# Extending the full-fp32 start-up path from three matmul groups to five, with the surrounding start-up waits and weight splits rearranged

A Trainium2 kernel in raw Bass, reviewed for correctness before it was run.

## The reference

~~~python
import numpy as np
import jax
import jax.numpy as jnp
def _softmax(x, axis=-1):
    return jax.nn.softmax(x, axis=axis)
def _gelu(x):
    return jax.nn.gelu(x, approximate=True)
def _silu(x):
    return jax.nn.silu(x)
def _sigmoid(x):
    return jax.nn.sigmoid(x)
def _layernorm(x, axis=-1, eps=1e-05):
    m = jnp.mean(x, axis=axis, keepdims=True)
    v = jnp.var(x, axis=axis, keepdims=True)
    return (x - m) / jnp.sqrt(v + eps)
def _scatter_add(tgt, idx, src, axis=0):
    return tgt.at[idx].add(src)
def _segment_sum(src, seg, n):
    return jax.ops.segment_sum(src, seg, n)
kernel_name = 'mk_rec_standalone_d1_rec_r8_cf6735'
def setup_inputs(seed: int=0):
    np.random.seed(seed)
    _w = jnp.asarray
    def _rec_inputs():
        import jax
        import jax.numpy as jnp
        _rk = jax.random.key(seed)
        r_sparse_embed = -0.000928989 + 1.00043 * jax.random.normal(jax.random.fold_in(_rk, 1), (512, 32, 16), jnp.float32)
        return r_sparse_embed
    r_sparse_embed = _rec_inputs()
    def _L0_rec_setup():
        import jax, jax.numpy as jnp
        import numpy as np
        NUM_FIELD = 32
        EMBED_DIM = 16
        BATCH = 256
        def _cin(x0, conv_params, split_flags):
            B, _, D = x0.shape
            x = x0
            results = []
            for (W, b), split in zip(conv_params, split_flags):
                h = x.shape[1]
                z = jnp.einsum('bhd,bmd->bhmd', x, x0).reshape(B, h * x0.shape[1], D)
                xk = jax.nn.relu(jnp.einsum('oc,bcd->bod', W, z) + b[None, :, None])
                if split:
                    half = xk.shape[1] // 2
                    x, xk = (xk[:, :half], xk[:, half:])
                else:
                    x = xk
                results.append(xk)
            return jnp.sum(jnp.concatenate(results, axis=1), axis=2)
        key = jax.random.key(seed)
        ks = jax.random.split(key, 6)
        def xavier(k, shape):
            fan_in, fan_out = (shape[1], shape[0])
            lim = np.sqrt(6.0 / (fan_in + fan_out))
            return jax.random.uniform(k, shape, jnp.float32, -lim, lim)
        sparse_embed = jax.random.normal(ks[0], (BATCH, NUM_FIELD, EMBED_DIM), jnp.float32)
        W1 = xavier(ks[1], (128, NUM_FIELD * 32))
        W2 = xavier(ks[2], (128, NUM_FIELD * 64))
        W3 = xavier(ks[3], (128, NUM_FIELD * 64))
        Wo = jax.random.normal(ks[4], (1, 256), jnp.float32) * np.sqrt(2.0 / (256 + 1))
        return {'sparse_embed': sparse_embed, 'W1': W1, 'b1': jnp.zeros((128,), jnp.float32), 'W2': W2, 'b2': jnp.zeros((128,), jnp.float32), 'W3': W3, 'b3': jnp.zeros((128,), jnp.float32), 'Wo': Wo, 'bo': jnp.zeros((1,), jnp.float32)}
    _L0_rec_all = _L0_rec_setup()
    _L0_rec_in = {k: v for k, v in _L0_rec_all.items() if k in ('W1', 'b1', 'W2', 'b2', 'W3', 'b3', 'Wo', 'bo')}
    del _L0_rec_all
    return {'r_sparse_embed': r_sparse_embed, 'L0_rec_W1': _L0_rec_in['W1'], 'L0_rec_b1': _L0_rec_in['b1'], 'L0_rec_W2': _L0_rec_in['W2'], 'L0_rec_b2': _L0_rec_in['b2'], 'L0_rec_W3': _L0_rec_in['W3'], 'L0_rec_b3': _L0_rec_in['b3'], 'L0_rec_Wo': _L0_rec_in['Wo'], 'L0_rec_bo': _L0_rec_in['bo']}
def reference(r_sparse_embed, L0_rec_W1, L0_rec_b1, L0_rec_W2, L0_rec_b2, L0_rec_W3, L0_rec_b3, L0_rec_Wo, L0_rec_bo):
    import jax
    import jax.numpy as jnp
    def _L0_rec_ref(sparse_embed, W1, b1, W2, b2, W3, b3, Wo, bo):
        import jax, jax.numpy as jnp
        import numpy as np
        NUM_FIELD = 32
        EMBED_DIM = 16
        BATCH = 256
        def _cin(x0, conv_params, split_flags):
            B, _, D = x0.shape
            x = x0
            results = []
            for (W, b), split in zip(conv_params, split_flags):
                h = x.shape[1]
                z = jnp.einsum('bhd,bmd->bhmd', x, x0).reshape(B, h * x0.shape[1], D)
                xk = jax.nn.relu(jnp.einsum('oc,bcd->bod', W, z) + b[None, :, None])
                if split:
                    half = xk.shape[1] // 2
                    x, xk = (xk[:, :half], xk[:, half:])
                else:
                    x = xk
                results.append(xk)
            return jnp.sum(jnp.concatenate(results, axis=1), axis=2)
        pooled = _cin(sparse_embed, [(W1, b1), (W2, b2), (W3, b3)], [True, True, False])
        return pooled @ Wo.T + bo
    y = _L0_rec_ref(r_sparse_embed, L0_rec_W1, L0_rec_b1, L0_rec_W2, L0_rec_b2, L0_rec_W3, L0_rec_b3, L0_rec_Wo, L0_rec_bo)
    return y
_drawn_inputs = setup_inputs
def setup_inputs(seed=0):
    import zlib
    import numpy as np
    out = dict(_drawn_inputs(seed))
    spreads = {'L0_rec_b1': (0.0, 0.1), 'L0_rec_b2': (0.0, 0.1), 'L0_rec_b3': (0.0, 0.1)}
    factors = {}
    for name, (base, spread) in spreads.items():
        noise = np.random.default_rng([zlib.crc32(name.encode()), seed]).standard_normal(out[name].shape)
        drawn = base * np.exp(spread * noise) if base else spread * noise
        out[name] = jnp.asarray(drawn.astype(out[name].dtype))
    for name, factor in factors.items():
        out[name] = (out[name] * factor).astype(out[name].dtype)
    return out
~~~

## The kernel before

This version passed the check below.

~~~python
from contextlib import ExitStack
import concourse.bass as bass
from concourse import mybir
F32 = mybir.dt.float32
F32R = mybir.dt.float32r
ALU = mybir.AluOpType
ACT = mybir.ActivationFunctionType
AX_X = mybir.AxisListType.X
P = 128
Q = 32
D = 16
BATCH = 512
N = BATCH * D
CH = 512
NCHUNK = N // CH
SAMPLES = CH // D
EARLY = BATCH - SAMPLES
HALF = 64
X_HALF = {1: slice(0, HALF), 2: slice(HALF, P)}
RESULTS = {1: slice(HALF, P), 2: slice(0, HALF), 3: slice(0, P)}
GT = 4
RING = 3
SPLIT = {1: (2,), 2: (3, 3, 3, 3), 3: (3, 3, 3, 3)}
BY_DVE = {1: (1,), 2: (1, 0, 1, 0), 3: (1, 0, 1, 0)}
ZX_BANK = {0: 1, 1: 0, 3: 1, 5: 0, 7: 1}
X_TILE = {1: 2, 2: 3, 3: 3}
POOL_TILE = {1: 3, 2: 1, 3: 1}
QUARTER = {1: 1, 2: 0, 3: 0}
ROWS = 2 * Q
PARTS = 3
ZT = 4
GROUPS = {layer: len(s) for layer, s in SPLIT.items()}
PER_ITER = sum(GROUPS.values())
DVE_PER_ITER = sum(n for by_dve in BY_DVE.values() for n in by_dve)
FIRST = {1: 0, 2: GROUPS[1], 3: GROUPS[1] + GROUPS[2]}
NATIVE_GROUPS = 3
NATIVE_CUT = 2
BSLOTS = 3
XSLOTS = 2
NAT1 = GT - SPLIT[1][0]
XT = GT + 2
XQ = GT
XREP = GT + 1
LOOP = (4, NCHUNK - 2)
LAYERS = {1: (2, 1, 3), 2: (3, 1, 2)}
DIRECT = {2: (1, 1), 3: (1, 0)}
HALVED = 3
def tile_places(layer):
    native = [(g, t) for g, s in enumerate(SPLIT[layer]) for t in range(GT - s)]
    split = [(g, t) for g, s in enumerate(SPLIT[layer]) for t in range(GT - s, GT)]
    return native, split
def split_part(layer, part):
    if layer == 1:
        return slice(0, sum(SPLIT[1]))
    middle = sum(SPLIT[layer][:GROUPS[layer] // 2])
    return (slice(0, middle), slice(middle, sum(SPLIT[layer])))[part]
def layers_of(i):
    return [layer for layer in in_order(i) if exists(i - layer + 1)]
def in_order(i):
    return LAYERS.get(i, (1, 2, 3)) if isinstance(i, int) else (1, 2, 3)
def positions(i):
    return [FIRST[layer] + g for layer in in_order(i) for g in range(GROUPS[layer])]
def groups_before(i):
    if isinstance(i, int) and (i < 2 or i > NCHUNK):
        return sum(GROUPS[layer] for k in range(i) for layer in layers_of(k))
    return i * PER_ITER + (sum(GROUPS[layer] for k in range(2) for layer in layers_of(k)) - 2 * PER_ITER)
def dve_tiles_before(i):
    if isinstance(i, int) and (i < 2 or i > NCHUNK):
        return sum(by_dve for k in range(i) for *_, by_dve in dve_tiles(k))
    return i * DVE_PER_ITER + (sum(by_dve for k in range(2) for *_, by_dve in dve_tiles(k)) - 2 * DVE_PER_ITER)
def dve_tiles(i):
    order = [(layer, g) for layer in layers_of(i) for g in range(GROUPS[layer])]
    return [(layer, g, 0 if is_native(groups_before(i) + k) else BY_DVE[layer][g])
            for k, (layer, g) in enumerate(order)]
def groups_through(layer, c):
    i = c + layer - 1
    if isinstance(i, int):
        here = layers_of(i)
        return groups_before(i) + sum(GROUPS[k] for k in here[:here.index(layer) + 1])
    return groups_before(i) + FIRST[layer] + GROUPS[layer]
def is_native(q):
    return isinstance(q, int) and q < NATIVE_GROUPS
def i_is(i, number):
    return isinstance(i, int) and i == number
def exists(chunk):
    return not isinstance(chunk, int) or 0 <= chunk < NCHUNK
def steps(i):
    found, q, e = [], groups_before(i), dve_tiles_before(i)
    for layer, g, by_dve in dve_tiles(i):
        found.append((FIRST[layer] + g, layer, g, q + len(found), e))
        e = e + by_dve
    return found
def parts_of(layer, g):
    by_dve = BY_DVE[layer][g]
    return GT - SPLIT[layer][g], GT + QUARTER[layer] - by_dve, by_dve
def slot_of(i, k):
    return (groups_before(i) + k) % RING if isinstance(i, int) else k % RING
assert groups_before(2) % RING == 0 and PER_ITER % RING == 0
def iterate(engine, body, last):
    for i in range(LOOP[0]):
        body(i)
    with engine.Fori(LOOP[0], LOOP[1]) as i:
        body(i)
    for i in range(LOOP[1], last + 1):
        body(i)
def cin_kernel(nc, xt, pick, w1, w2, w3, cols, bo, out):
    with ExitStack() as ctx:
        def sb(name, shape, dt=F32):
            return ctx.enter_context(nc.sbuf_tensor(name, shape, dt))
        def sem(name):
            return ctx.enter_context(nc.semaphore(name))
        nat = {layer: len(tile_places(layer)[0]) for layer in (1, 2, 3)}
        spl = {layer: len(tile_places(layer)[1]) for layer in (1, 2, 3)}
        w1_sb = sb("w1_sb", [P, 2 * GT + 2, P])
        w_raw = {1: sb("w1_sum", [P, GT * GROUPS[1], P]), 2: sb("w2_raw", [P, GT * GROUPS[2], P]),
                 3: sb("w3_raw", [P, GT * GROUPS[3], P])}
        wh = {layer: sb(f"w{layer}_high", [P, spl[layer], P], F32R) for layer in (1, 2, 3)}
        wl = {layer: sb(f"w{layer}_low", [P, spl[layer], P], F32R) for layer in (1, 2, 3)}
        wq_raw = w1_sb[:, 2 * GT:, :]
        wq = sb("wq", [P, 2, P], F32R)
        cols_sb = sb("cols_sb", [P, 5])
        bo_sb = sb("bo_sb", [1, 1])
        shifted = sb("shifted", [P, XSLOTS * XT * CH])
        b_fac = sb("b_fac", [P, BSLOTS * 8 * CH])
        z = sb("z", [P, RING, ZT, CH])
        zh = sb("zh", [P, RING, PARTS, CH], F32R)
        zl = sb("zl", [P, RING, PARTS, CH], F32R)
        x_out = {layer: sb(f"x{layer}_sb", [P, CH]) for layer in (1, 2)}
        results12 = sb("results12", [P, CH])
        results3 = sb("results3", [P, CH])
        a_rep = {2: sb("a2_rep", [P, 2, CH]), 3: sb("a3_rep", [P, 2, CH])}
        z_fifth = results3
        pick_sb = w_raw[3][0:Q, 0:2 * GT, :]
        pooled12 = sb("pooled12", [P, BATCH + SAMPLES])
        pooled3 = sb("pooled3", [P, BATCH])
        terms = sb("terms", [P, EARLY])
        ones = sb("ones", [P, 1])
        out_sb = sb("out_sb", [1, BATCH])
        def psum(name, shape):
            return ctx.enter_context(nc.psum_tensor(name, shape, F32))
        x_ps = psum("x_ps", [P, CH])
        a_ps = psum("a_ps", [P, 2, CH])
        zx_ps = psum("zx_ps", [P, 2, CH])
        y_ps = {layer: psum(f"y{layer}_ps", [P, CH]) for layer in (1, 2, 3)}
        w1_loaded = sem("w1_loaded")
        w1_rest_loaded = sem("w1_rest_loaded")
        w_loaded = {2: (sem("w2_loaded"), sem("w2_rest_loaded")),
                    3: (sem("w3_loaded"), sem("w3_rest_loaded"))}
        cols_loaded = sem("cols_loaded")
        bo_loaded = sem("bo_loaded")
        w1_summed = sem("w1_summed")
        w1_rest_summed = sem("w1_rest_summed")
        w_rounded = {layer: sem(f"w{layer}_rounded") for layer in (1, 2, 3)}
        w_split = {layer: sem(f"w{layer}_split") for layer in (1, 2, 3)}
        wq_rounded = sem("wq_rounded")
        wq_made = sem("wq_made")
        x0_loaded = sem("x0_loaded")
        x_loaded = sem("x_loaded")
        fields_loaded = sem("fields_loaded")
        pick_loaded = sem("pick_loaded")
        b0_picked = sem("b0_picked")
        b0_made = sem("b0_made")
        b_half_loaded = {c: (sem(f"b{c}_loaded"), sem(f"b{c}_rest_loaded")) for c in range(1, HALVED)}
        b_loaded = sem("b_loaded")
        x_in_psum = sem("x_in_psum")
        a_spread = {2: (sem("a2_0_spread"), sem("a2_1_spread")),
                    3: (sem("a3_0_spread"), sem("a3_1_spread"))}
        a_in_psum = {2: (sem("a2_0_in_psum"), sem("a2_1_in_psum")),
                     3: (sem("a3_0_in_psum"), sem("a3_1_in_psum"))}
        z_native_ready = sem("z_native_ready")
        z_ready = sem("z_ready")
        zh_ready = sem("zh_ready")
        zl_ready = sem("zl_ready")
        zx_ready = sem("zx_ready")
        zxh_ready = sem("zxh_ready")
        zxl_ready = sem("zxl_ready")
        pick_banks = (zx_ps[:, 0, :], zx_ps[:, 1, :], x_ps[:], y_ps[3][:])
        z_fifth_ready = sem("z_fifth_ready")
        group_used = sem("group_used")
        x_ready = {layer: sem(f"x{layer}_ready") for layer in (1, 2)}
        results_ready = {layer: sem(f"results{layer}_ready") for layer in (1, 2, 3)}
        pooled12_done = sem("pooled12_done")
        pooled3_done = sem("pooled3_done")
        zeros_set = sem("zeros_set")
        ones_set = sem("ones_set")
        terms_made = sem("terms_made")
        last_begun = sem("last_begun")
        out_summed = sem("out_summed")
        out_ready = sem("out_ready")
        out_stored = sem("out_stored")
        LAST = (NCHUNK - 1) * ROWS * CH
        X_DMAS, B_DMAS, A_DMAS = 8, 4, (2, 3)
        def bank(layer, c):
            return y_ps[2] if layer == 3 and i_is(c, NCHUNK - 1) else y_ps[layer]
        block = ctx.enter_context(nc.Block())
        @block.sync
        def _(sp):
            def rows_of(c, first, partitions, tiles):
                run = bass.AP(xt.tensor, first * CH, partitions + tiles[:-1] + [[1, LAST + tiles[-1][1]]])
                n = bass.ds(c * (ROWS * CH), tiles[-1][1])
                return run[:, n] if len(tiles) == 1 else run[:, :, n]
            def load_x(c):
                if not isinstance(c, int) or c > 1:
                    sp.wait_ge(x_loaded, (c - 1) * (16 * X_DMAS))
                place = (c % XSLOTS) * (XT * CH)
                loaded = x0_loaded if i_is(c, 0) else x_loaded
                for r in range(P // Q):
                    sp.dma_start(shifted[Q * r:Q * r + Q, bass.ds(place, GT * CH)],
                                 rows_of(c, GT * r, [[CH, Q]], [[1, GT * CH]])).then_inc(loaded, 16)
                    if r > 0 or not i_is(c, 0):
                        load_ends(c, r, place, loaded)
            def load_ends(c, r, place, loaded):
                ends = shifted[Q * r:Q * r + Q, bass.ds(place + XQ * CH, 2 * CH)].rearrange("p (t n) -> p t n", t=2)
                sp.dma_start(ends, rows_of(c, Q // 2, [[CH, Q]], [[Q // 2 * CH, 2], [1, CH]])).then_inc(loaded, 16)
            def load_b(c, parts=None):
                if not isinstance(c, int) or c > HALVED:
                    sp.wait_ge(b_loaded, (c - HALVED) * (16 * B_DMAS))
                if not isinstance(c, int) or c >= BSLOTS:
                    sp.wait_ge(z_native_ready, groups_before(c))
                for j, end, loaded in parts or ((0, 8, b_loaded),):
                    size = (end - j) * CH
                    dst = b_fac[:, bass.ds((c % BSLOTS) * (8 * CH) + j * CH, size)]
                    for m in range(4):
                        sp.dma_start(dst[Q * m:Q * m + Q], rows_of(c, 8 * m + j, [[0, Q]], [[1, size]])
                                     ).then_inc(loaded, 16)
            def spread(layer, c, halves=(0, 1)):
                sp.wait_ge(x_ready[layer], c + 1)
                top = X_HALF[layer].start
                for k, to, rows, count in ((0, 0, 0, 2), (0, 2, 0, 2), (1, 1, 0, 2), (1, 3, 0, 1), (1, 0, 1, 1)):
                    if k in halves:
                        sp.dma_start(a_rep[layer + 1][Q * to:Q * (to + count), k, :],
                                     x_out[layer][top + Q * rows:top + Q * (rows + count), :]
                                     ).then_inc(a_spread[layer + 1][k], 16)
            def load_w(layer, w, part):
                middle = nat[layer] + split_part(layer, 0).stop
                tiles = slice(0, middle) if part == 0 else slice(middle, GT * GROUPS[layer])
                sp.dma_start(w_raw[layer][:, tiles, :], w[:, tiles, :]).then_inc(w_loaded[layer][part], 16)
            def load_b_half(c, j):
                load_b(c, ((4 * j, 4 * j + 4, b_half_loaded[c][j]),))
            load_ends(0, 0, 0, fields_loaded)
            sp.dma_start(pick_sb, pick).then_inc(pick_loaded, 16)
            load_x(0)
            sp.dma_start(w1_sb[:, 0:2 * NAT1], w1[:, 0:2 * NAT1]).then_inc(w1_loaded, 16)
            sp.dma_start(w1_sb[:, 2 * NAT1:], w1[:, 2 * NAT1:]).then_inc(w1_rest_loaded, 16)
            sp.dma_start(cols_sb[:], cols).then_inc(cols_loaded, 16)
            load_w(2, w2, 0)
            load_w(2, w2, 1)
            load_x(1)
            sp.wait_ge(b0_picked, 2 * GT)
            load_w(3, w3, 0)
            load_w(3, w3, 1)
            sp.wait_ge(x_ready[1], 1)
            load_x(2)
            load_b_half(1, 0)
            load_b_half(1, 1)
            spread(2, 0, (1,))
            load_b_half(2, 0)
            spread(1, 1)
            load_b_half(2, 1)
            load_x(3)
            sp.dma_start(bo_sb[:], bo).then_inc(bo_loaded, 16)
            def body(i):
                if i_is(i, 0) or i_is(i, 1):
                    return
                if exists(i):
                    spread(1, i)
                if exists(i + 2):
                    load_x(i + 2)
                if exists(i - 1):
                    spread(2, i - 1)
                if exists(i + 1):
                    load_b(i + 1)
            iterate(sp, body, NCHUNK)
            sp.wait_ge(out_ready, 2)
            sp.dma_start(out.rearrange("b o -> o b"), out_sb[:]).then_inc(out_stored, 16)
            sp.wait_ge(out_stored, 16)
        @block.scalar
        def _(act):
            def x_to_psum(c):
                act.wait_ge(x_loaded, c * (16 * X_DMAS))
                nc.scalar.activation(x_ps[:], shifted[:, bass.ds((c % XSLOTS) * (XT * CH) + XREP * CH, CH)], ACT.Copy
                                     ).then_inc(x_in_psum, 1)
            def a_to_psum(layer, half, c):
                if isinstance(c, int) and c < DIRECT[layer][half]:
                    act.wait_ge(x_ready[layer - 1], c + 1)
                    top = X_HALF[layer - 1].start
                    size = (HALF, Q)[half]
                    for to, row in (((0, 0), (HALF, 0)), ((Q, 0), (2 * Q, Q), (3 * Q, 0), (0, Q)))[half]:
                        copy = nc.scalar.activation(a_ps[to:to + size, half, :],
                                                    x_out[layer - 1][top + row:top + row + size, :], ACT.Copy)
                    copy.then_inc(a_in_psum[layer][half], 1)
                    return
                act.wait_ge(a_spread[layer][half], (c + 1 - DIRECT[layer][half]) * (16 * A_DMAS[half]))
                nc.scalar.activation(a_ps[:, half, :], a_rep[layer][:, half, :], ACT.Copy
                                     ).then_inc(a_in_psum[layer][half], 1)
            def x_to_sbuf(layer, c):
                act.wait_ge(group_used, groups_through(layer, c))
                if i_is(c, 0) and layer == 1:
                    act.wait_ge(cols_loaded, 16)
                x = X_HALF[layer]
                for half in range(2):
                    if isinstance(c, int) and 0 < c <= DIRECT[layer + 1][half]:
                        act.wait_ge(a_in_psum[layer + 1][half], c)
                nc.scalar.activation(x_out[layer][x, :], bank(layer, c)[x, :], ACT.Relu,
                                     bias=cols_sb[x, layer - 1:layer]).then_inc(x_ready[layer], 1)
            def results_to_sbuf(layer, c):
                results, rows = (results12, results12, results3)[layer - 1], RESULTS[layer]
                if layer == 2:
                    act.wait_ge(pooled12_done, c + 1)
                elif not isinstance(c, int) or c > 0:
                    act.wait_ge(pooled12_done if layer == 1 else pooled3_done, c)
                nc.scalar.activation(results[rows, :], bank(layer, c)[rows, :], ACT.Relu,
                                     bias=cols_sb[rows, layer - 1:layer]).then_inc(results_ready[layer], 1)
            def y_to_sbuf(layer, c):
                if layer < 3:
                    x_to_sbuf(layer, c)
                else:
                    act.wait_ge(group_used, groups_through(layer, c))
                results_to_sbuf(layer, c)
            def b_from_psum(half):
                for j in range(GT * half, GT * half + GT):
                    act.wait_ge(b0_picked, j + 1)
                    nc.scalar.activation(b_fac[:, j * CH:(j + 1) * CH], pick_banks[j % GT], ACT.Copy
                                         ).then_inc(b0_made, 1)
            def round_w(layer, part):
                if layer > 1:
                    act.wait_ge(w_loaded[layer][part], 16)
                tiles = split_part(layer, part)
                nc.scalar.activation(wh[layer][:, tiles, :], w_raw[layer][:, nat[layer]:, :][:, tiles, :], ACT.Copy
                                     ).then_inc(w_rounded[layer], 1)
            b_from_psum(0)
            act.wait_ge(w1_rest_summed, 1)
            nc.scalar.activation(wq[:], wq_raw, ACT.Copy).then_inc(wq_rounded, 1)
            round_w(1, 0)
            round_w(2, 0)
            round_w(2, 1)
            def body(i):
                here = {step[0]: (step, k) for k, step in enumerate(steps(i))}
                for pos in positions(i):
                    if pos in here and not is_native(here[pos][0][3]):
                        (pos, layer, g, q, e), k = here[pos]
                        slot, (native, end, by_dve) = slot_of(i, k), parts_of(layer, g)
                        act.wait_ge(z_ready, q + 1)
                        nc.scalar.activation(zh[:, slot, 0:end - native, :], z[:, slot, native:end, :], ACT.Copy
                                             ).then_inc(zh_ready, 1)
                        if by_dve:
                            act.wait_ge(zx_ready, e + 1)
                            nc.scalar.activation(zh[:, slot, end - native, :], zx_ps[:, ZX_BANK[pos], :], ACT.Copy
                                                 ).then_inc(zxh_ready, 1)
                    if i_is(i, 0):
                        if pos == 0:
                            x_to_sbuf(1, 0)
                            a_to_psum(2, 0, 0)
                            b_from_psum(1)
                            a_to_psum(2, 1, 0)
                            results_to_sbuf(1, 0)
                        continue
                    if i_is(i, 1):
                        if pos == 3:
                            round_w(3, 0)
                        if pos == 4:
                            x_to_psum(1)
                            round_w(3, 1)
                        if pos == 0:
                            x_to_sbuf(2, 0)
                            a_to_psum(3, 0, 0)
                        continue
                    if i_is(i, 2):
                        if pos == 6:
                            a_to_psum(3, 1, 0)
                            results_to_sbuf(2, 0)
                            y_to_sbuf(1, 1)
                        if pos == 7:
                            a_to_psum(2, 0, 1)
                            x_to_psum(2)
                        if pos == 0:
                            a_to_psum(2, 1, 1)
                        if pos == 2:
                            y_to_sbuf(1, 2)
                        if pos == 4:
                            a_to_psum(2, 0, 2)
                            x_to_psum(3)
                        continue
                    if pos == 0 and i_is(i, NCHUNK):
                        act.wait_ge(z_native_ready, groups_before(i))
                    if pos == 0 and exists(i - 1):
                        a_to_psum(2, 1, i - 1)
                    if pos == 1 and i_is(i, 3):
                        y_to_sbuf(2, 1)
                    if pos == 3 and exists(i - 2):
                        a_to_psum(3, 0, i - 2)
                    if pos == 5 and exists(i - 2):
                        a_to_psum(3, 1, i - 2)
                    if pos == (6 if i_is(i, NCHUNK + 1) else 3) and exists(i - 3):
                        y_to_sbuf(3, i - 3)
                    if pos == 4 and exists(i):
                        y_to_sbuf(1, i)
                    if pos == 5 and exists(i + 1):
                        x_to_psum(i + 1)
                    if pos == 7 and exists(i):
                        a_to_psum(2, 0, i)
                    if pos == (6 if i_is(i, NCHUNK) else 7) and exists(i - 1):
                        y_to_sbuf(2, i - 1)
            iterate(act, body, NCHUNK + 2)
        @block.gpsimd
        def _(pool):
            nc.gpsimd.memset(ones[:], 1.0).then_inc(ones_set, 1)
            nc.gpsimd.memset(pooled3[:], 0.0).then_inc(zeros_set, 1)
            pool.wait_ge(w1_rest_loaded, 16)
            nc.gpsimd.tensor_tensor(w_raw[1][:, NAT1:, :], w1_sb[:, 2 * NAT1:GT + NAT1, :],
                                    w1_sb[:, GT + NAT1:2 * GT, :], ALU.add).then_inc(w1_rest_summed, 1)
            def split_w(layer, part):
                pool.wait_ge(w_rounded[layer], part + 1)
                tiles = split_part(layer, part)
                nc.gpsimd.tensor_tensor(wl[layer][:, tiles, :], w_raw[layer][:, nat[layer]:, :][:, tiles, :],
                                        wh[layer][:, tiles, :].bitcast(F32), ALU.subtract).then_inc(w_split[layer], 1)
            split_w(2, 0)
            split_w(2, 1)
            def body(i):
                for k, (pos, layer, g, q, e) in enumerate(steps(i)):
                    if is_native(q):
                        continue
                    if i_is(i, 1) and pos == 4:
                        split_w(3, 0)
                    if i_is(i, 2) and pos == 5:
                        split_w(3, 1)
                    slot, (native, end, by_dve) = slot_of(i, k), parts_of(layer, g)
                    pool.wait_ge(zh_ready, q - NATIVE_GROUPS + 1)
                    nc.gpsimd.tensor_tensor(zl[:, slot, 0:end - native, :], z[:, slot, native:end, :],
                                            zh[:, slot, 0:end - native, :].bitcast(F32), ALU.subtract
                                            ).then_inc(zl_ready, 1)
            iterate(pool, body, NCHUNK + 1)
        @block.vector
        def _(dve):
            def pool_dims(results, pooled, rows, block):
                return nc.vector.tensor_reduce(pooled[rows, bass.ds(block * SAMPLES, SAMPLES)],
                                               results[rows, :].rearrange("p (b d) -> p b d", d=D),
                                               AX_X, ALU.add)
            def pool12(i):
                if exists(i):
                    dve.wait_ge(results_ready[1], i + 1)
                if exists(i - 1):
                    dve.wait_ge(results_ready[2], i)
                rows = RESULTS[1] if i_is(i, 0) else RESULTS[2] if i_is(i, NCHUNK) else slice(0, P)
                pool_dims(results12, pooled12, rows, i).then_inc(pooled12_done, 1)
            def early_samples():
                dve.wait_ge(cols_loaded, 16)
                dve.wait_ge(pooled3_done, NCHUNK - 1)
                nc.vector.tensor_scalar(terms[:], pooled3[:, 0:EARLY], cols_sb[:, 4:5], None, ALU.mult
                                        ).then_inc(terms_made, 1)
                dve.wait_ge(pooled12_done, NCHUNK + 1)
                dve.wait_ge(terms_made, 1)
                for rows, first in ((RESULTS[1], 0), (RESULTS[2], SAMPLES)):
                    nc.vector.scalar_tensor_tensor(terms[rows, :], pooled12[rows, first:first + EARLY],
                                                   cols_sb[rows, 3:4], terms[rows, :], ALU.mult, ALU.add
                                                   ).then_inc(terms_made, 1)
            def pool3(c):
                dve.wait_ge(results_ready[3], c + 1)
                pool_dims(results3, pooled3, RESULTS[3], c).then_inc(pooled3_done, 1)
            def multiply(dst, factor, others):
                return nc.vector.tensor_tensor(dst, factor.unsqueeze(1).to_broadcast(list(dst.shape)), others,
                                               ALU.mult)
            def product(i, step, k):
                pos, layer, g, q, e = step
                c, slot, (native, end, by_dve) = i - (layer - 1), slot_of(i, k), parts_of(layer, g)
                if layer == 1:
                    others = shifted[:, bass.ds((c % XSLOTS) * (XT * CH), XT * CH)
                                     ].rearrange("p (t n) -> p t n", t=XT)
                    if is_native(q):
                        factor = others[:, XREP, :]
                        dve.wait_ge(fields_loaded, 16)
                        dve.wait_ge(x0_loaded, 16 * (X_DMAS - 1))
                    else:
                        factor = x_ps[:]
                        dve.wait_ge(x_in_psum, c)
                        dve.wait_ge(x_loaded, c * (16 * X_DMAS))
                else:
                    half, j = divmod(g, GROUPS[layer] // 2)
                    others = b_fac[:, bass.ds((c % BSLOTS) * (8 * CH) + GT * j * CH, GT * CH)
                                   ].rearrange("p (j n) -> p j n", j=GT)
                    if layer == 2 and i_is(c, 0):
                        dve.wait_ge(b0_made, GT * (j + 1))
                    elif layer == 2 and isinstance(c, int) and c < HALVED:
                        dve.wait_ge(b_half_loaded[c][j], 16 * B_DMAS)
                    elif layer == 2 and g == 0:
                        dve.wait_ge(b_loaded, (c - HALVED + 1) * (16 * B_DMAS))
                    factor = a_ps[:, half, :]
                    dve.wait_ge(a_in_psum[layer][half], c + 1)
                if not isinstance(q, int) or q >= RING:
                    dve.wait_ge(group_used, q - (RING - 1))
                if is_native(q):
                    multiply(z[:, slot, 0:NATIVE_CUT, :], factor, others[:, 0:NATIVE_CUT, :]
                             ).then_inc(z_native_ready, 1)
                    if i_is(i, 0):
                        dve.wait_ge(w1_loaded, 16)
                        nc.vector.tensor_tensor(w_raw[1][:, 0:NAT1, :], w1_sb[:, 0:NAT1, :],
                                                w1_sb[:, NAT1:2 * NAT1, :], ALU.add).then_inc(w1_summed, 1)
                    multiply(z[:, slot, NATIVE_CUT:, :], factor, others[:, NATIVE_CUT:GT, :]).then_inc(z_ready, 1)
                    if layer == 1:
                        multiply(z_fifth[:].unsqueeze(1), factor, others[:, XQ:XQ + 1, :]).then_inc(z_fifth_ready, 1)
                    return
                pool = POOL_TILE[layer] if by_dve else native
                multiply(z[:, slot, native:end, :], factor, others[:, pool:pool + end - native, :]).then_inc(z_ready, 1)
                if by_dve:
                    done = e - 1 if pos == 1 else e
                    if not isinstance(e, int) or done > 0:
                        dve.wait_ge(zxl_ready, done)
                    bank = ZX_BANK[pos]
                    multiply(zx_ps[:, bank:bank + 1, :], factor, others[:, X_TILE[layer]:X_TILE[layer] + 1, :]
                             ).then_inc(zx_ready, 1)
                multiply(z[:, slot, 0:native, :], factor, others[:, 0:native, :]).then_inc(z_native_ready, 1)
            def subtract(i, step, k):
                pos, layer, g, q, e = step
                slot, (native, end, by_dve) = slot_of(i, k), parts_of(layer, g)
                dve.wait_ge(zxh_ready, e + 1)
                nc.vector.tensor_tensor(zl[:, slot, end - native, :], zx_ps[:, ZX_BANK[pos], :],
                                        zh[:, slot, end - native, :].bitcast(F32), ALU.subtract
                                        ).then_inc(zxl_ready, 1)
            def body(i):
                here = {s[0]: (s, k) for k, s in enumerate(steps(i))}
                before = None
                for pos in positions(i):
                    if pos in here:
                        product(i, *here[pos])
                    if before in here and before in ZX_BANK and not is_native(here[before][0][3]):
                        subtract(i, *here[before])
                    before = pos
                    if i_is(i, 0):
                        if pos == 0:
                            dve.wait_ge(wq_rounded, 1)
                            nc.vector.tensor_tensor(wq[Q:2 * Q, 0, :], wq_raw[Q:2 * Q, 0, :],
                                                    wq[Q:2 * Q, 0, :].bitcast(F32), ALU.subtract).then_inc(wq_made, 1)
                            dve.wait_ge(w_rounded[1], 1)
                            nc.vector.tensor_tensor(wl[1][:], w_raw[1][:, nat[1]:, :], wh[1][:].bitcast(F32),
                                                    ALU.subtract).then_inc(w_split[1], 1)
                        continue
                    if i_is(i, 1):
                        if pos == 4:
                            pool12(0)
                        if pos == 0:
                            subtract(i, *here[0])
                            break
                        continue
                    if i_is(i, 2):
                        if pos == 8:
                            pool12(1)
                        continue
                    if pos == (4 if i_is(i, 3) else 1) and exists(i - 2):
                        pool12(i - 1)
                    if pos == (7 if i_is(i, NCHUNK + 1) else 5) and exists(i - 3):
                        pool3(i - 3)
                    if pos == 8 and i_is(i, NCHUNK + 1):
                        early_samples()
            iterate(dve, body, NCHUNK + 2)
            dve.wait_ge(out_summed, 1)
            dve.wait_ge(bo_loaded, 16)
            nc.vector.tensor_scalar(out_sb[:, 0:EARLY], y_ps[1][0:1, 0:EARLY], bo_sb[0:1, 0:1], None, ALU.add
                                    ).then_inc(out_ready, 1)
            dve.wait_ge(out_summed, 2)
            nc.vector.tensor_scalar(out_sb[:, EARLY:], y_ps[3][0:1, 0:SAMPLES], bo_sb[0:1, 0:1], None, ALU.add
                                    ).then_inc(out_ready, 1)
        @block.tensor
        def _(pe):
            def dot(column, rows, part, first, start=False, stop=False):
                return nc.tensor.matmul(y_ps[3][0:1, 0:SAMPLES], cols_sb[rows, column:column + 1],
                                        part[rows, first:first + SAMPLES], start=start, stop=stop)
            def pick_b(half):
                for j in range(GT * half, GT * half + GT):
                    if half:
                        pe.wait_ge(b0_made, j - GT + 1)
                    nc.tensor.matmul(pick_banks[j % GT], pick_sb[:, j, :], shifted[0:Q, XREP * CH:(XREP + 1) * CH],
                                     start=True, stop=True).then_inc(b0_picked, 1)
            pe.wait_ge(zeros_set, 1)
            for _ in range(2):
                nc.tensor.matmul(y_ps[2][:], pooled3[:, 0:P], pooled3[:], start=True, stop=True)
            pe.wait_ge(fields_loaded, 16)
            pe.wait_ge(pick_loaded, 16)
            pick_b(0)
            def body(i):
                if i_is(i, 1):
                    pick_b(1)
                for k, (pos, layer, g, q, e) in enumerate(steps(i)):
                    c, slot, (native, end, by_dve) = i - (layer - 1), slot_of(i, k), parts_of(layer, g)
                    y = bank(layer, c)[:]
                    if g == 0 and layer == 3 and i_is(c, NCHUNK - 1):
                        pe.wait_ge(results_ready[2], NCHUNK)
                    elif g == 0 and (not isinstance(c, int) or c > 0):
                        pe.wait_ge(results_ready[layer], c)
                    natives, splits = tile_places(layer)
                    if is_native(q):
                        if layer == 1:
                            pe.wait_ge(w1_summed, 1)
                        else:
                            pe.wait_ge(w_loaded[layer][0], 16)
                        pe.wait_ge(z_native_ready, q + 1)
                        for t in range(GT):
                            if t == NATIVE_CUT:
                                if layer == 1:
                                    pe.wait_ge(w1_rest_summed, 1)
                                pe.wait_ge(z_ready, q + 1)
                            weights = w_raw[layer][:, (natives + splits).index((g, t)), :]
                            mm = nc.tensor.matmul(y, weights, z[:, slot, t, :], start=(g == 0 and t == 0), stop=False)
                        if layer == 1:
                            pe.wait_ge(z_fifth_ready, c + 1)
                            mm = nc.tensor.matmul(y, wq_raw[:, 1, :], z_fifth[:], start=False, stop=True)
                        mm.then_inc(group_used, 1)
                        continue
                    if i_is(i, 1) and layer == 1:
                        pe.wait_ge(w_split[1], 1)
                        pe.wait_ge(wq_made, 1)
                    if layer == 2 and i_is(i, 1) and g == 2:
                        pe.wait_ge(w_split[2], 2)
                    if layer == 3 and i_is(i, 2) and g in (0, 2):
                        pe.wait_ge(w_split[3], g // 2 + 1)
                    by_pool = end - native - QUARTER[layer]
                    pool = POOL_TILE[layer] if by_dve else native
                    places = [(t, splits.index((g, pool + t))) for t in range(by_pool)]
                    x_part = end - native
                    x_weights = splits.index((g, X_TILE[layer])) if by_dve else None
                    pe.wait_ge(zh_ready, q - NATIVE_GROUPS + 1)
                    for t, w in places:
                        nc.tensor.matmul(y, wh[layer][:, w, :], zh[:, slot, t, :],
                                         start=(g == 0 and t == 0), stop=False)
                        nc.tensor.matmul(y, wl[layer][:, w, :], zh[:, slot, t, :], start=False, stop=False)
                    if layer == 1:
                        nc.tensor.matmul(y, wq[:, 0, :], zh[:, slot, by_pool, :], start=False, stop=False)
                    if by_dve:
                        pe.wait_ge(zxh_ready, e + 1)
                        for weights in (wh, wl):
                            nc.tensor.matmul(y, weights[layer][:, x_weights, :], zh[:, slot, x_part, :],
                                             start=False, stop=False)
                    pe.wait_ge(z_native_ready, q + 1)
                    for t in range(native):
                        nc.tensor.matmul(y, w_raw[layer][:, natives.index((g, t)), :], z[:, slot, t, :],
                                         start=False, stop=False)
                    last = g == GROUPS[layer] - 1
                    pe.wait_ge(zl_ready, q - NATIVE_GROUPS + 1)
                    for t, w in places:
                        end_here = last and not by_dve and not QUARTER[layer] and t == by_pool - 1
                        mm = nc.tensor.matmul(y, wh[layer][:, w, :], zl[:, slot, t, :], start=False, stop=end_here)
                    if layer == 1:
                        mm = nc.tensor.matmul(y, wq[:, 1, :], zl[:, slot, by_pool, :], start=False,
                                              stop=(last and not by_dve))
                    if by_dve:
                        pe.wait_ge(zxl_ready, e + 1)
                        mm = nc.tensor.matmul(y, wh[layer][:, x_weights, :], zl[:, slot, x_part, :],
                                              start=False, stop=last)
                    mm.then_inc(group_used, 1)
            iterate(pe, body, NCHUNK + 1)
            pe.wait_ge(pooled12_done, NCHUNK + 1)
            pe.wait_ge(results_ready[3], NCHUNK - 1)
            dot(3, RESULTS[1], pooled12, EARLY, start=True).then_inc(last_begun, 1)
            pe.wait_ge(ones_set, 1)
            pe.wait_ge(terms_made, 3)
            nc.tensor.matmul(y_ps[1][0:1, 0:EARLY], ones[:], terms[:], start=True, stop=True).then_inc(out_summed, 1)
            pe.wait_ge(last_begun, 1)
            dot(3, RESULTS[2], pooled12, EARLY + SAMPLES)
            pe.wait_ge(pooled3_done, NCHUNK)
            dot(4, RESULTS[3], pooled3, EARLY, stop=True).then_inc(out_summed, 1)
def tiles_on_host(w, layer):
    native, split = tile_places(layer)
    return w[:, [g * GT + t for g, t in native + split], :]
def kernel(r_sparse_embed, L0_rec_W1, L0_rec_b1, L0_rec_W2, L0_rec_b2, L0_rec_W3, L0_rec_b3,
           L0_rec_Wo, L0_rec_bo):
    import numpy as np
    import concourse.bacc as bacc
    from concourse.bass_utils import run_bass_kernel_spmd as run
    x = np.asarray(r_sparse_embed).reshape(NCHUNK, SAMPLES, Q, D).transpose(0, 2, 1, 3).reshape(NCHUNK, Q, CH)
    roll = np.r_[HALF:P, 0:HALF]
    W1 = np.asarray(L0_rec_W1).reshape(P, Q, Q)
    h = np.arange(Q)[None, :, None]
    shift = (np.arange(4)[None, None, :] + 4 * np.arange(4)[:, None, None])
    w1a = W1[:, h, (h + shift) % Q].transpose(1, 2, 3, 0).reshape(P, 4, P)
    w1b = W1[:, (h + shift) % Q, h].transpose(1, 2, 3, 0).reshape(P, 4, P)
    k = np.arange(Q)
    w1q = np.stack([np.tile(W1[:, k, (k + Q // 2) % Q].T, (4, 1))] * 2, axis=1)
    w1b[:Q, 0], w1q[2 * Q:, 0], w1q[Q:, 1] = 0, 0, 0
    def blocks(W, layer):
        w = np.asarray(W).reshape(P, 2, Q, 4, 8).transpose(3, 2, 1, 4, 0)
        w = np.stack([w[m][:, ::-1] if m % 2 else w[m] for m in range(4)])
        return tiles_on_host(w.reshape(P, 16, P), layer)
    Wo = np.asarray(L0_rec_Wo)[0]
    arrays = {
        "xt": np.concatenate([x, x], axis=1),
        "pick": np.repeat(np.eye(Q, dtype=x.dtype).reshape(Q, 4, 8).transpose(0, 2, 1), Q, axis=2),
        "w1": np.concatenate([w1a[:, :NAT1], w1b[:, :NAT1], w1a[:, NAT1:], w1b[:, NAT1:], w1q], axis=1),
        "w2": blocks(np.asarray(L0_rec_W2)[roll], 2), "w3": blocks(L0_rec_W3, 3),
        "cols": np.stack([np.asarray(L0_rec_b1), np.asarray(L0_rec_b2)[roll], np.asarray(L0_rec_b3),
                          Wo[:P][roll], Wo[P:]], axis=1),
        "bo": np.asarray(L0_rec_bo).reshape(1, 1),
    }
    arrays = {f"{n}_dram": np.ascontiguousarray(a) for n, a in arrays.items()}
    nc = bacc.Bacc("TRN2", target_bir_lowering=False, num_devices=1)
    args = [nc.dram_tensor(n, a.shape, F32, kind="ExternalInput").ap() for n, a in arrays.items()]
    args.append(nc.dram_tensor("out_dram", (BATCH, 1), F32, kind="ExternalOutput").ap())
    cin_kernel(nc, *args)
    return run(nc, [arrays], core_ids=[0]).results[0]["out_dram"]
~~~

## The change

At start-up, the first groups multiply unrounded fp32 tiles directly, so they need neither the rounded weights nor the high/low split of z. The change widens that path to cover layer 1 and all four layer-2 groups of chunk 0, so the tensor engine no longer waits for layer 2's split weights in iteration 1. The `w_split[2]` wait moves to the first split layer-2 group in iteration 2. Both halves of layer 3's weight split now run on GpSimd in iteration 1, where that engine has become free.

~~~diff
--- before.py
+++ after.py
@@ -32,9 +32,9 @@
 GROUPS = {layer: len(s) for layer, s in SPLIT.items()}
 PER_ITER = sum(GROUPS.values())
 DVE_PER_ITER = sum(n for by_dve in BY_DVE.values() for n in by_dve)
 FIRST = {1: 0, 2: GROUPS[1], 3: GROUPS[1] + GROUPS[2]}
-NATIVE_GROUPS = 3
+NATIVE_GROUPS = 5
 NATIVE_CUT = 2
 BSLOTS = 3
 XSLOTS = 2
 NAT1 = GT - SPLIT[1][0]
@@ -358,8 +358,9 @@
                     if i_is(i, 1):
                         if pos == 3:
                             round_w(3, 0)
                         if pos == 4:
+                            act.wait_ge(b0_made, 2 * GT)
                             x_to_psum(1)
                             round_w(3, 1)
                         if pos == 0:
                             x_to_sbuf(2, 0)
@@ -417,14 +418,13 @@
             split_w(2, 0)
             split_w(2, 1)
             def body(i):
                 for k, (pos, layer, g, q, e) in enumerate(steps(i)):
-                    if is_native(q):
-                        continue
                     if i_is(i, 1) and pos == 4:
                         split_w(3, 0)
-                    if i_is(i, 2) and pos == 5:
                         split_w(3, 1)
+                    if is_native(q):
+                        continue
                     slot, (native, end, by_dve) = slot_of(i, k), parts_of(layer, g)
                     pool.wait_ge(zh_ready, q - NATIVE_GROUPS + 1)
                     nc.gpsimd.tensor_tensor(zl[:, slot, 0:end - native, :], z[:, slot, native:end, :],
                                             zh[:, slot, 0:end - native, :].bitcast(F32), ALU.subtract
@@ -590,26 +590,27 @@
                     if is_native(q):
                         if layer == 1:
                             pe.wait_ge(w1_summed, 1)
                         else:
-                            pe.wait_ge(w_loaded[layer][0], 16)
+                            pe.wait_ge(w_loaded[layer][g // 2], 16)
                         pe.wait_ge(z_native_ready, q + 1)
                         for t in range(GT):
                             if t == NATIVE_CUT:
                                 if layer == 1:
                                     pe.wait_ge(w1_rest_summed, 1)
                                 pe.wait_ge(z_ready, q + 1)
                             weights = w_raw[layer][:, (natives + splits).index((g, t)), :]
-                            mm = nc.tensor.matmul(y, weights, z[:, slot, t, :], start=(g == 0 and t == 0), stop=False)
+                            mm = nc.tensor.matmul(y, weights, z[:, slot, t, :], start=(g == 0 and t == 0),
+                                                  stop=(layer == 2 and g == GROUPS[2] - 1 and t == GT - 1))
                         if layer == 1:
                             pe.wait_ge(z_fifth_ready, c + 1)
                             mm = nc.tensor.matmul(y, wq_raw[:, 1, :], z_fifth[:], start=False, stop=True)
                         mm.then_inc(group_used, 1)
                         continue
                     if i_is(i, 1) and layer == 1:
                         pe.wait_ge(w_split[1], 1)
                         pe.wait_ge(wq_made, 1)
-                    if layer == 2 and i_is(i, 1) and g == 2:
+                    if layer == 2 and i_is(i, 2) and g == 0:
                         pe.wait_ge(w_split[2], 2)
                     if layer == 3 and i_is(i, 2) and g in (0, 2):
                         pe.wait_ge(w_split[3], g // 2 + 1)
                     by_pool = end - native - QUARTER[layer]
~~~

## The check

The check is the build for the chip, then a run in the instruction-level simulator with its race detector on. The run must end, and the outputs must be finite and agree with the reference within bounds. The ways it can end:

A. it passes
B. a data race: two accesses to the same memory (SBUF, PSUM or DRAM) that nothing orders, a PSUM bank conflict among them
C. a semaphore race: a wait that different increments can meet, or an increment or clear that is not ordered with a wait and can change what the wait sees
D. deadlock or hang: instructions wait on each other for ever, whether the build finds the cycle, the simulator stops, or the run times out
E. NaN or inf turns up in an output or on the way
F. wrong values: finite, but they differ from the reference by more than the check allows
G. a read of memory that was never written or still holds another tile's data, or an access out of bounds
H. the build refuses the kernel: no space, an operand or instruction that the hardware rules do not allow, or a check of the builder such as low-precision accumulation
I. the chip stops the program with an error

## The review, before the run

**Numbering.** Iteration 0 is q=0 (layer 1). Iteration 1 runs layer 2 as q=1..4, then layer 1 chunk 1 as q=5. Iteration 2 starts at q=6 with layer 3. With `NATIVE_GROUPS = 5`, exactly q=0..4 are native, and every q inside the `Fori` stays non-native.

**Counts.** Native and split products each raise `z_ready` and `z_native_ready` once, so both still reach q+1. `zh_ready` and `zl_ready` start at q=5, and `q - NATIVE_GROUPS + 1` gives 1 there.
- `dve_tiles` gives zero for native groups, so q=5 has e=0 and waits on no earlier `zxl_ready`.
- `dve_tiles_before(2)` is 1 and `dve_tiles_before(3)` is 6. Walking iteration 2 gives `zxl_ready` = 2, 3, 4, 5, 6, which matches.
- DVE skips `subtract` for native position 3 and still runs it explicitly for position 0.

**Weights.** `load_w(2, …, 0)` carries tiles 0..9: four native tiles plus the split tiles of g=0,1. Part 1 carries 10..15 for g=2,3. `w_loaded[layer][g // 2]` is therefore right; g=2,3 also need native tiles 2 and 3, covered by the earlier part-0 wait. Tile t of z pairs with `(natives + splits).index((g, t))`, the same pairing as the split path.

**Accumulation.** g=0,t=0 starts the group in `y_ps[2]`. The new `stop` falls on g=3,t=3. Layer 1 still stops on `z_fifth`.

**Least trusted place: orderings that came through the removed ACT waits on q=3 and q=4.** Between iteration 0 and q=5, ACT now writes only `wh[3]` and `x_ps`.
- `x_ps` is `pick_banks[2]`, which ACT reads at j=2 and j=6. The new `act.wait_ge(b0_made, 2 * GT)` closes that, and PE's writes were closed by `b0_picked`. DVE does not read `x_ps` before q=5, which waits for `x_in_psum`.
- `zx_ps` bank 1 (DVE at q=5) was a pick bank. DVE waited `b0_made` 8 at q=2.
- `y_ps[3]` (PE at q=6) was also a pick bank. PE waited `z_native_ready` 3, which follows DVE's `b0_made` 8 wait.
- `a_ps` half 0 is overwritten by `a_to_psum(3, 0, 0)`. ACT has by then waited `z_ready` 6, so DVE has finished q=1..4. Half 1 is rewritten later still.
- `y_ps[2]` is read after `group_used` 5. PE's next write there waits `results_ready[2]` 1.

**Ring reuse.** Before writing z, q=3 waits `group_used` 1, q=4 waits 2, q=5 waits 3 and q=6 waits 4. Native slots have no ACT or GpSimd readers. The zh and zl slots are written by q=5 (slot 2), then q=6 and q=7, before PE reads them.

**Layer-2 and layer-3 splits.** The first split layer-2 group is now q=11, and the moved wait `i_is(i, 2) and g == 0` stands before it. GpSimd runs `split_w(3,0)` and `split_w(3,1)` before q=5's zl, placed ahead of the native `continue`. PE still waits `w_split[3]` 1 and 2.

**Deadlock.** GpSimd waits `w_rounded[3]` 2. ACT raises it at position 4 after `w_loaded[3][1]`, which SP issues after `b0_picked` 8. PE reaches `pick_b(1)` before q=1, needing only `b0_made` 4. ACT's `round_w(3, …)` needs nothing from GpSimd. DVE q=5 needs `x_in_psum` 1 and `group_used` 3. ACT then needs `group_used` 5, which PE reaches without any zh or zl. No cycle.

**DMA reuse.** `load_x(2)` and `load_x(3)` follow `x_ready[1]` 1 and 2, and `load_x(2)` also SP's `b0_picked` 8 wait, which covers PE's `pick_b(1)` reads, so both come after all readers of those slots. `load_b(3)` waits `z_native_ready` 15. Its last group, q=14, is a split product, where that increment comes last; the native order, where it comes first, does not matter here.

**Numerics.** Two more groups use unrounded fp32, so accuracy does not fall. Shapes and allocations are unchanged.

Chances: A 0.90, B 0.04, C 0.01, D 0.02, E 0.002, F 0.015, G 0.005, H 0.005, I 0.003.

Forecast: A

## The result

The version passed the check. It also gave the right result on a Trainium2 chip.

## An earlier try

An earlier version of this change read memory that it had not written, or went out of bounds:

~~~text
RuntimeError: Attempt to read data for sbuf tensor w3_low (id: 15) accessed memory that's uninitialized
~~~

From that version to this one:

~~~diff
--- before.py
+++ after.py
@@ -419,12 +419,11 @@
             split_w(2, 1)
             def body(i):
                 for k, (pos, layer, g, q, e) in enumerate(steps(i)):
-                    if is_native(q):
-                        continue
                     if i_is(i, 1) and pos == 4:
                         split_w(3, 0)
-                    if i_is(i, 2) and pos == 5:
                         split_w(3, 1)
+                    if is_native(q):
+                        continue
                     slot, (native, end, by_dve) = slot_of(i, k), parts_of(layer, g)
                     pool.wait_ge(zh_ready, q - NATIVE_GROUPS + 1)
                     nc.gpsimd.tensor_tensor(zl[:, slot, 0:end - native, :], z[:, slot, native:end, :],
~~~

## Which parts matter

Each of these was run through the same check:

- the change without its part at lines 362 to 362 (from `x_to_psum(1)`) of the kernel before: failed with a data race ("RaceCondition: Single-core race (core 0) / WRITE(x_ps) without proper synchronization with prior op READ(x_ps) which is Activation instruction #14, but this WRITE is only synchronized with Activation instructions through #9. / Prior Instruction I-403 : ACT Activation wait:S[b0_picked]>=7 out=[dt.float32@b_fac_set+3072:[[12288, 128], [1, 512]]] in=[dt.float32@x_ps_set:[[512, 128], [1, 512]], 0, 1, 0] func=ActivationFunctionType.Copy  update:S[b0_made]++1")
- the change without its part at lines 594 to 594 (from `pe.wait_ge(w_loaded[layer][0], 16)`) of the kernel before: passed the check

## Why

**`x_ps` in iteration 1: the explicit wait carries the result.** `x_ps` is `pick_banks[2]`, so ACT reads it in `b_from_psum(1)` at j=6, and `x_to_psum(1)` later overwrites it. In the kernel before, ACT waited `z_ready` for q=3. DVE's q=2 product had already waited `b0_made` 8, so the order came for free.

With five native groups, ACT has no `z_ready` wait ahead of position 4. The replacement is `act.wait_ge(b0_made, 2 * GT)`. The run without it failed with a race on exactly this pair.

The report's numbers can be counted from the code, ACT activations from one:
- four copies in `b_from_psum(0)`, then one for `wq`, then three from `round_w`;
- `x_to_sbuf(1, 0)` is #9;
- the two copies of `a_to_psum(2, 0, 0)` are #10 and #11;
- j=4, 5, 6 are #12, #13, #14.

"Through #9" fits the last ACT result that ACT itself had waited for, `x_ready[1]`. The checker did not accept ACT's program order as ordering this write after that read.

**`wl[3]`: code must not hang off a skipped group.** Layer 2's g=3, position 4 of iteration 1, is q=4 and is now native. In the earlier try the native `continue` stood first, so `split_w(3, 0)` was never emitted. `split_w(3, 1)` still ran at iteration 2, position 5, and raised `w_split[3]` to 1.

PE's g=0 wait asks only for 1, so it could pass, and PE's first `wl[3]` read there is split tile 0, which nobody had written. The tool reported an uninitialised read of `w3_low`. PE's g=2 wait for 2 could never have been met, but the read failed first. Moving both calls above the `continue` cures both.

**`w_loaded[layer][g // 2]`: correct, but not needed for the check.** Part 1 holds tiles 10 to 15, which g=2 and g=3 read. With `[0]` the kernel still passed.

The code gives a chain. ACT waits `w_loaded[2][1]` in `round_w(2, 1)` and only later runs `a_to_psum(2, 1, 0)`. DVE's product for g=2 waits that `a_in_psum`, and PE waits DVE's `z_native_ready`. The wait states the dependency locally; the chain already supplies it.

**Counts.** Native groups are q=0 to 4. `zh_ready` and `zl_ready` start at q=5, where `q - NATIVE_GROUPS + 1` is 1. Each product raises `z_ready` and `z_native_ready` once on either path. A constant out of step with the number of native groups would shift every later `zh_ready` and `zl_ready` wait (not run).

**`a_ps` half 0.** `a_to_psum(3, 0, 0)` follows ACT's `z_ready` 6 wait for q=5 and the `group_used` 5 wait in `x_to_sbuf(2, 0)`. Both come after DVE has read the half for q=1 and q=2.

**Not settled.** No run leaves out the moved `w_split[2]` wait or the new `stop` flag, so whether the check needs either is unknown.

## On a chip

The final version also gave the right result on a Trainium2 chip, so the simulator pass is borne out there for the run shown. The versions without the `b0_made` wait and with `w_loaded[layer][0]` have no chip result shown. The chain that replaces the latter wait rests on the code and the simulator pass.

## The review in hindsight

The forecast was right. The deciding step was to name the orderings that came through the removed ACT waits as the least trusted place, and then to ask for three of the four pick banks what orders ACT's reads before the next writer (`zx_ps` bank 0 was not named). For `x_ps` the review said "The new `act.wait_ge(b0_made, 2 * GT)` closes that", and the run without that line raced on the same read and write.

It also checked that both `split_w(3, …)` calls stand "ahead of the native `continue`", which is the point where the earlier try failed.

One thing was left unsaid. The review derived `w_loaded[layer][g // 2]` as right from the tile numbers, and it is. It did not notice that `round_w(2, 1)`, `a_to_psum(2, 1, 0)` and DVE's product already order that load before PE, so the index is not what makes the check pass. The moved `w_split[2]` wait was placed correctly, but its necessity was not examined.

## What to carry to other kernels

When a change makes some trips skip an engine's work, list every wait that disappears with that work, and for each buffer the engine touches next ask which semaphore now orders it, earlier accesses by the same engine included. Look also for unrelated calls placed under the skipped condition: a producer that is never emitted can leave a counting semaphore satisfied by another producer, so the consumer goes on to unwritten data. A wait that matches the data it guards may still be redundant through a longer chain; a run without it shows whether the check needs it, not that it is safe to drop, so trace the chain as well.
